# A change to a kernel

A Trainium2 kernel in raw Bass. Each change is traced through the code before it is run; then its result is given, and at the end why.

## The inputs

From the reference program:

~~~python
kernel_name = 'mk_seq_preln_d1_jaxref_r4_e22d92'
~~~

The reference program's inputs, by name, type and shape:

~~~text
L0_attn_x: float32 [4, 2048, 256]
L0_attn_mask: int32 [4, 512]
L0_attn_Wq: float32 [256, 256]
L0_attn_bq: float32 [256]
L0_attn_Wk: float32 [256, 256]
L0_attn_bk: float32 [256]
L0_attn_Wv: float32 [256, 256]
L0_attn_bv: float32 [256]
L0_attn_Wo: float32 [256, 256]
L0_attn_bo: float32 [256]
L0_ffn_router_w: float32 [8, 256]
L0_ffn_w1: float32 [8, 512, 256]
L0_ffn_b1: float32 [8, 512]
L0_ffn_w2: float32 [8, 256, 512]
L0_ffn_b2: float32 [8, 256]
~~~

## The kernel

This version passes the check below. Parts that the changes do not touch are left out, as marked.

~~~python
import math
from contextlib import ExitStack
import concourse.bass as bass
from concourse import mybir
F32, F16, BF16 = mybir.dt.float32, mybir.dt.float16, mybir.dt.bfloat16
I32, U32 = mybir.dt.int32, mybir.dt.uint32
ACT = mybir.ActivationFunctionType
ALU = mybir.AluOpType
AX = mybir.AxisListType
P = 128
B, S, D = 4, 2048, 256
H, HD = 16, 16
E, F = 8, 512
T = B * S
C = 128
STEPS = S // C
KC = D // P
VC = HD + 1
HC = H // KC
PAIRS = H // 2
STACK = 3 * 2 * HD
FC = F // P
MT = 256
# ... lines 24 to 33 left out
ROW = D + 4
TOKEN, PROB1, PROB2, FIRST = range(D, ROW)
WS = 16.0
QS = 0.5
EPS = 1e-5
DEN_EPS = 1e-6 * QS * QS
C_IDENT, C_IOTA8, C_CAPS, C_TRI8, C_TILES = 0, 128, 136, 144, 208
# ... lines 41 to 46 stand in the diff
    import numpy as np
    p = np.arange(P)
    f = np.zeros((P, C_END), np.float32)
# ... lines 50 to 60 left out
    h[:, H_ONES:] = 1
# ... lines 62 to 66 left out
def build(nc, x, wqkvo, bqk, bv, bo, rw, w1, b1, w2, b2, cf, ch, cb, out):
    qk_dram = nc.dram_tensor("qk_parts", (2, 2, 4, P, B * C), F16, kind="Internal").ap()
    xg_dram = nc.dram_tensor("expert_in", (ROWS, ROW), F32, kind="Internal").ap()
    x_steps = x.rearrange("(b i p) d -> i p b d", b=B, p=C)
    out_steps = out[0:T].rearrange("(b i p) d -> i p b d", b=B, p=C)
    with ExitStack() as ctx:
        def sem(name):
            return ctx.enter_context(nc.semaphore(name))
        def sb(name, shape, dt, where=ctx):
            return where.enter_context(nc.sbuf_tensor(name, shape, dt))
        def ps(name):
            return ctx.enter_context(nc.psum_tensor(name, [P, 512], F32))
        w1s = sb("w1s", [P, 2, E * KC, F], F16)
        was = sb("was", [P, 2, 4, KC, D], F16)
        cfs = sb("cfs", [P, C_END], F32)
        chs = sb("chs", [P, H_END], F16)
# ... lines 83 to 88 left out
        att = ExitStack()
        kst = sb("kst", [P, 2, PAIRS, B * C], F16, att)
        qst = sb("qst", [P, 2, PAIRS, 2, B * C], F16, att)
        ahl = sb("ahl", [P, 2, 2, H * C], F16, att)
        vhl = sb("vhl", [P, 2, 2, B, H * VC], F16, att)
        v = sb("v", [P, 2, B, H, VC], F32, att)
        qf = sb("qf", [P, 2, 2, B * C], F32, att)
        kf = sb("kf", [P, 2, B * C], F32, att)
        qkhl = sb("qkhl", [P, 2, 2 * KC, B * C], F16, att)
        bqks = sb("bqks", [P, 4], F32, att)
# ... lines 99 to 105 stand in the diff
        xr = sb("xr", [P, 2, B, D], F32, att)
        st1 = sb("st1", [P, B, 6], F32, att)
        mv1 = sb("mv1", [P, B, 3], F32, att)
# ... lines 109 to 115 left out
        xn = sb("xn", [P, B, D], F32, att)
        xT = sb("xT", [P, 2, KC, B * C], F16, att)
        et = sb("et", [P, 2, B * C], F32, att)
        lt = sb("lt", [P, 2, B * C], F32, att)
        kn = sb("kn", [P, B, D], F32, att)
# ... lines 121 to 123 left out
        at = sb("at", [P, D], F32, att)
        aT = sb("aT", [P, 2, KC, C], F16, att)
        x1 = sb("x1", [P, B, D], F32, att)
        xn2 = sb("xn2", [P, 2, B, ROW], F32, att)
        xn2T = sb("xn2T", [P, 2, KC, C], F32, att)
# ... lines 129 to 141 stand in the diff
        att.close()
        past = et[:].rearrange("p a n -> p (a n)")[:, 0:NS * E].rearrange("p (t e) -> p t e", e=E)
        past_rows = lt[:].rearrange("p a n -> p (a n)")[:, 0:NS * E].rearrange("p (t e) -> p t e", e=E)
# ... lines 145 to 155 left out
        w2s = sb("w2s", [P, 2, E, FC, D], F16, moe)
        w2raw = sb("w2raw", [P, E, FC, D], F32, moe)
        b2s = sb("b2s", [P, E, D], F32, moe)
        xg = sb("xg", [P, 2, 2, ROW], F32, moe)
        gT = sb("gT", [P, 2, 2, KC * MT], F16, moe)
        g = sb("g", [P, 2, FC, MT], F32, moe)
        ghl = sb("ghl", [P, 2, 2, FC, MT], F16, moe)
        yt = sb("yt", [P, 2, 2, D], F32, moe)
# ... lines 164 to 169 left out
        pF = [ps("pF0"), ps("pF1")]
        pS = [ps("pS0"), ps("pS1")]
        pO = ps("pO")
# ... lines 173 to 178 stand in the diff
        mask16 = cbs[:, B_MASK:B_MASK + C].unsqueeze(1).to_broadcast([P, 4, C])
        route_bank = lambda c, b: [pR, pS[0], pS[1], pF[0]][b] if c == STEPS + 1 else pR
        route_copy = lambda c, b: xn[:, b] if c == STEPS + 1 else xn2T[:, b % 2].rearrange("p k n -> p (k n)")
        score_bank = lambda front, n: (pS + pF)[n] if not front else pS[n % 2]
        LOGITS, POS, COUNT = KC * C, KC * C + B * E, KC * C + 2 * B * E
# ... lines 184 to 195 left out
        qst_zero, zero_col, pow_set = sem("qst_zero"), sem("zero_col"), sem("pow_set")
        pads_set, pads_out, spare_out = sem("pads_set"), sem("pads_out"), sem("spare_out")
        x_in = sem("x_in")
# ... lines 199 to 205 stand in the diff
        stack_in = [sem("stack_in0"), sem("stack_in1")]
        v_ps, v_done, v_hi, v_lo = sem("v_ps"), sem("v_done"), sem("v_hi"), sem("v_lo")
        kn_ps, kn_done = sem("kn_ps"), sem("kn_done")
        sc_ps, sc_hi, sc_lo = sem("sc_ps"), sem("sc_hi"), sem("sc_lo")
        o_ps, den_add, den_rec, at_done = sem("o_ps"), sem("den_add"), sem("den_rec"), sem("at_done")
        u_ps, ut_done, state_new = sem("u_ps"), sem("ut_done"), sem("state_new")
        aT_ps, aT_hi, aT_lo, wo_ps = sem("aT_ps"), sem("aT_hi"), sem("aT_lo"), sem("wo_ps")
# ... lines 213 to 225 stand in the diff
        def iterations(engine, body):
            body(0, 0)
# ... lines 228 to 244 left out
        rows_T = [pR, pF[0]]
        hidden = [pS, [pO, pA]]
        y_bank = [pU, pF[1]]
        def tiles(engine, body, first=-2):
# ... lines 249 to 279 left out
        def feature_rows(m, par):
            return qf[:, par, m] if m < 2 else kf[:, m - 2]
# ... lines 282 to 285 left out
        def _(sp):
            sp.dma_start(xs[:], x_steps[0]).then_inc(x_in, 16)
            sp.dma_start(cfs[:], cf).then_inc(cf_in, 16)
            sp.dma_start(bqks[:], bqk).then_inc(consts_in, 16)
            sp.dma_start(chs[:], ch).then_inc(consts_in, 16)
            sp.dma_start(bvs[:], bv.partition_broadcast(P)).then_inc(consts_in, 16)
            sp.dma_start(bos[:], bo.partition_broadcast(P)).then_inc(consts_in, 16)
# ... lines 293 to 295 left out
            def body(j, c, front=True, back=True):
# ... lines 297 to 300 left out
                if nx:
                    sp.wait_ge(xn_done, 4 * i + 4)
                    sp.dma_start(xs[:], x_steps[bass.ds(i + 1, 1)].rearrange("i p b d -> p (i b) d")).then_inc(x_in, 16)
                if ro:
                    sp.wait_ge(x1_done, 4 * r + 4)
# ... lines 306 to 312 stand in the diff
                        sp.wait_ge(qk_lo, 4 * i + 2 * t + 2)
                        if c >= 2 and t == 0:
                            sp.wait_ge(stack_in[par], 144 * (j + c // 2))
                        sp.dma_start(qk_dram[par, t].rearrange("m p n -> p m n"), qkhl[:, t]).then_inc(sent, 16)
# ... lines 317 to 319 left out
                    for t, sent in enumerate((q_out, k_out)):
# ... lines 321 to 328 left out
                        for part in range(3):
                            if t == 1:
                                src = rows[1, part // 2].rearrange("(a r) n -> r a n", r=2 * HD)
                                sp.dma_start(kst[2 * HD * part:2 * HD * (part + 1), par], src).then_inc(stack_in[par], 16)
                                continue
                            src = rows[0, part % 2].rearrange("(a e d) n -> e d a n", e=2, d=HD)
                            for e in range(2):
                                r0 = 2 * HD * part + HD * e
                                sp.dma_start(qst[r0:r0 + HD, par, :, e], src[e]).then_inc(stack_in[par], 16)
# ... lines 338 to 340 left out
                if fr and nx and c > 0:
                    sp.wait_ge(w1_lo, i + 1)
                    sp.dma_start(w1raw[:], w1[:, bass.ds(i * F + F, F)]).then_inc(w1_in, 16)
                if c == 2:
                    sp.wait_ge(pads_set, 3)
                    for n in range(E):
                        sp.dma_start(xg_dram[DUMMY + n * MT:DUMMY + (n + 1) * MT].rearrange("(s p) d -> p s d", p=P),
                                     pads[:]).then_inc(pads_out, 16)
                        sp.dma_start(out[T + (n + 1) * MT:T + (n + 2) * MT].rearrange("(s p) d -> p s d", p=P),
                                     pads[:, :, 0:D]).then_inc(spare_out, 16)
# ... lines 351 to 355 left out
                if c == STEPS:
                    for n in range(W2Q):
                        sp.wait_ge(*((sc_ps, 16 * STEPS) if n < W2Q // 2 else (o_ps, 4 * STEPS)))
                        sp.dma_start(w2raw[:, n * W2E:(n + 1) * W2E].rearrange("p e f d -> p (e f d)"),
                                     w2[:, n * W2E * FC * D:(n + 1) * W2E * FC * D]).then_inc(w2_in[n], 16)
# ... lines 361 to 364 left out
            for e in range(E):
                row = sp.value_load(tails_i[0:1, e:e + 1], min_val=0, max_val=ROWS - MT)
                sp.dma_start(xg_dram[bass.ds(row, MT)].rearrange("(s p) d -> p s d", p=P), pads[:]).then_inc(tail_out, 16)
            sp.wait_ge(tab, TAB)
            def load(j, c):
# ... lines 370 to 373 left out
                rows = [sp.value_load(table[0:1, 0, bass.ds(n, 1)], min_val=0, max_val=ROWS - size) for n in slots(j, c)]
# ... lines 375 to 382 left out
                for h, row in enumerate(rows):
                    part = xg[:, c % 2, h:h + 1] if is_split(j, c) else xg[:, c % 2]
                    sp.dma_start(part, xg_dram[bass.ds(row, size), :].rearrange("(s p) d -> p s d", p=P)).then_inc(xg_in[c % 2], 16)
# ... lines 386 to 397 stand in the diff
                s, _ = front_of(j, c - 1)
                r, _ = front_of(j, c - 2)
# ... lines 400 to 402 left out
                par, sp_ = c % 2, (c - 1) % 2
                first_s, first_r = c == 1, c == 2
                def first_transposes():
                    if c >= 1:
                        pe.wait_ge(v_done, 2 * i)
                    for b in range(B):
                        pe.wait_ge(xn_done, 4 * i + b + 1)
                        for k in range(KC):
                            mm = nc.tensor.transpose(pF[k][:, b * C:(b + 1) * C], xn[:, b, k * P:(k + 1) * P], ident)
                            if b == B - 1:
                                mm.then_inc(xT_ps, 1)
                def x_transposes(k):
                    if k == 0:
                        pe.wait_ge(xn_done, 4 * i + 4)
                    if c >= 1:
                        pe.wait_ge(v_done, 2 * i - 1 + k)
                    for b in range(B):
                        mm = nc.tensor.transpose(pF[k][:, b * C:(b + 1) * C], xn[:, b, k * P:(k + 1) * P], ident)
                    mm.then_inc(xT_ps, 1)
                def project(m):
# ... lines 423 to 430 left out
                    split3(pF[m % 2][:], lambda a, k: was[:, a, w, k, k0:k0 + P], lambda a, k: xT[:, a, k], KC,
                           ((0, 0), (1, 0), (0, 1)), (xT_lo, 2 * i + 2) if m == 0 else None).then_inc(qk_ps, 1)
                def values(n):
# ... lines 434 to 436 left out
                    for b in (2 * n, 2 * n + 1):
                        mm = split3(pF[n][:, (b % 2) * D:(b % 2 + 1) * D], lambda a, k: xT[:, a, k, b * C:(b + 1) * C],
                                    lambda a, k: was[:, a, 2, k], KC)
                    mm.then_inc(v_ps, 1)
                def k_rows(n):
                    if n == 0:
                        pe.wait_ge(qk_f, 4 * s + 4)
                        if not first_s:
# ... lines 445 to 447 left out
                    for b in (2 * n, 2 * n + 1):
                        for k in range(KC):
                            c0 = (b % 2) * D + k * P
                            mm = nc.tensor.transpose(pU[:, c0:c0 + P], kf[:, k, b * C:(b + 1) * C], ident)
                    mm.then_inc(kn_ps, 1)
                def scores(b, n):
# ... lines 454 to 458 left out
                    elif not (first_s and 4 * b + n < 2):
# ... lines 460 to 462 left out
                    for e in range(2):
                        pr = 2 * n + e
                        mm = nc.tensor.matmul(o[:, e * 2 * C:(e + 1) * 2 * C], kst[0:STACK, sp_, pr, b * C:(b + 1) * C],
                                              qst[0:STACK, sp_, pr, :, b * C:(b + 1) * C], start=False, stop=(e == 1),
                                              skip_group_check=True)
                    mm.then_inc(sc_ps, 1)
                def attend(b):
                    g = 4 * s + b
                    if first_s:
# ... lines 472 to 474 left out
                    if not (first_s and b == 0):
# ... lines 476 to 481 left out
                    for h in range(H):
                        for a, b_ in ((0, 0), (0, 1), (1, 0)):
                            mm = nc.tensor.matmul(pO[:, h * VC:(h + 1) * VC], ahl[:, b % 2, a, h * C:(h + 1) * C],
                                                  vhl[:, sp_, b_, b, h * VC:(h + 1) * VC], start=False,
                                                  stop=(h == H - 1 and a == 1), skip_group_check=True)
                    mm.then_inc(o_ps, 1)
                    pe.wait_ge(kn_done, 2 * s + 2)
                    if not (first_s and b == 0):
                        pe.wait_ge(ut_done, g)
                    for k in range(KC):
                        mm = nc.tensor.matmul(pU[:, k * HC * VC:(k + 1) * HC * VC], kn[:, b, k * P:(k + 1) * P],
                                              v[:, sp_, b, k * HC:(k + 1) * HC].rearrange("p h c -> p (h c)"), start=True, stop=True)
                    mm.then_inc(u_ps, 1)
                def out_transpose(s, b):
                    g = 4 * s + b
                    pe.wait_ge(at_done, g + 1)
                    for k in range(KC):
                        mm = nc.tensor.transpose(pA[:, k * C:(k + 1) * C], at[:, k * P:(k + 1) * P], ident)
                    mm.then_inc(aT_ps, 1)
                def out_project(s, b):
                    g = 4 * s + b
# ... lines 503 to 509 stand in the diff
                    if b == 0 and not first_r:
                        pe.wait_ge(slot_done, r)
                    for k in range(KC):
                        mm = nc.tensor.transpose(route_bank(c, b)[:, k * C:(k + 1) * C], xn2[:, c % 2, b, k * P:(k + 1) * P], ident)
                    mm.then_inc(xn2T_ps, 1)
                def route_logits(b):
                    g = 4 * r + b
                    pe.wait_ge(xn2T_done, g + 1)
                    for k in range(KC):
                        mm = nc.tensor.matmul(pR[:, LOGITS + b * E:LOGITS + (b + 1) * E],
                                              route_copy(c, b)[:, k * C:(k + 1) * C], rws[:, k],
                                              start=(k == 0), stop=(k == KC - 1))
                    mm.then_inc(lg_ps, 1)
                def route_positions():
                    pe.wait_ge(cnt_done, q + 1)
                    o = pR[:, POS:POS + B * E]
                    nc.tensor.matmul(o, chs[:, H_TRI:H_TRI + P], cnt[:].rearrange("p b e -> p (b e)"), start=True, stop=False,
                                     skip_group_check=True)
                    for d in range(1, B):
                        nc.tensor.matmul(o[:, d * E:], chs[:, H_ONES:H_ONES + P],
                                         cnt[:, 0:B - d].rearrange("p b e -> p (b e)"), start=False, stop=False,
                                         skip_group_check=True)
                    for d in range(B):
                        mm = nc.tensor.matmul(pR[:, COUNT:COUNT + E], chs[:, H_ONES:H_ONES + P], cnt[:, d], start=False,
                                              stop=(d == B - 1), skip_group_check=True)
                    mm.then_inc(pos_ps, 1)
# ... lines 536 to 635 left out
            def tile(j, c):
                t, th = front_of(j, c)
                def hidden_layer():
# ... lines 639 to 646 left out
                    for f in range(FC):
                        for h, e in enumerate(experts):
                            c0 = h * P
                            mm = split3(hidden[p1][f // 2][:, (f % 2) * MT + c0:(f % 2) * MT + c0 + width],
# ... lines 651 to 654 left out
                def turn():
# ... lines 656 to 658 left out
                    for k in range(KC):
                        for s in range(halves(j, c + 2)):
                            mm = nc.tensor.transpose(rows_T[c % 2][:, k * MT + s * P:k * MT + (s + 1) * P],
                                                     xg[:, c % 2, s, k * P:(k + 1) * P], ident)
                    mm.then_inc(gt_ps, 1)
                def second_layer():
# ... lines 665 to 670 left out
                    for s in range(halves(j, c)):
                        e = experts[s % len(experts)]
                        mm = split3(y_bank[c % 2][:, s * D:(s + 1) * D], lambda a, f: ghl[:, c % 2, a, f, s * P:(s + 1) * P],
# ... lines 674 to 688 left out
        def _(act):
# ... lines 690 to 701 left out
            def weight_high(w):
                nc.scalar.activation(was[:, 0, w], raw.rearrange("p (w k n) -> p w k n", w=4, k=KC)[:, w], ACT.Copy,
                                     scale=WS).then_inc(wsplit_hi, 1)
# ... lines 705 to 711 left out
            def body(j, c, front=True, back=True):
# ... lines 713 to 718 left out
                par = c % 2
# ... lines 720 to 735 left out
                def feature_in(m):
# ... lines 737 to 740 left out
                    nc.scalar.activation(e_, pF[m % 2][:], ACT.Relu, bias=negb[:, m:m + 1], scale=-1.0 / WS).then_inc(qk_neg, 1)
                    nc.scalar.activation(l_, pF[m % 2][:], ACT.Relu, bias=linb[:, m:m + 1], scale=QS / WS).then_inc(qk_lin, 1)
                def feature_exp(m):
                    e_ = et[:, m % 2]
                    act.wait_ge(qk_neg, 8 * i + 2 * m + 1)
                    nc.scalar.activation(e_, e_, ACT.Exp, bias=cfs[:, C_LN:C_LN + 1], scale=-1.0).then_inc(qk_neg, 1)
# ... lines 747 to 749 left out
                def qk_high(m):
# ... lines 751 to 753 left out
                    nc.scalar.activation(qkhl[:, m // 2, m % KC], feature_rows(m, par), ACT.Copy).then_inc(qk_hi, 1)
                def v_high(i=i):
                    par = 0 if c == 1 and front else c % 2
# ... lines 757 to 759 left out
                    nc.scalar.activation(vhl[:, par, 0].rearrange("p b n -> p (b n)"),
                                         v[:, par].rearrange("p b h c -> p (b h c)"), ACT.Copy).then_inc(v_hi, 1)
                def row_copy(b):
# ... lines 763 to 766 left out
                    nc.scalar.activation(route_copy(c, b), route_bank(c, b)[:, 0:KC * C],
                                         ACT.Copy).then_inc(xn2T_done, 1)
                def out_hi(s, b):
                    g = 4 * s + b
                    act.wait_ge(aT_ps, g + 1)
                    nc.scalar.activation(aT[:, 0].rearrange("p k n -> p (k n)"), pA[:, 0:KC * C], ACT.Copy).then_inc(aT_hi, 1)
                def w1_high(i=i):
                    act.wait_ge(w1_in, 16 * i + 16)
                    nc.scalar.activation(w1s[:, 0, bass.ds(i, 1)].rearrange("p i f -> p (i f)"), w1raw[:], ACT.Copy,
                                         scale=WS).then_inc(w1_hi, 1)
# ... lines 777 to 779 left out
                if c == 0:
                    for w in range(1, 4):
# ... lines 782 to 787 stand in the diff
                    out_hi(r, 3)
                if bk:
                    score_hi(0, 1)
# ... lines 791 to 798 stand in the diff
                if fr and c >= 2:
                    w1_high()
# ... lines 801 to 870 left out
            def w2_high(n):
                act.wait_ge(w2_in[n], 16)
                nc.scalar.activation(w2s[:, 0, n * W2E:(n + 1) * W2E].rearrange("p e f d -> p (e f d)"),
                                     w2raw[:, n * W2E:(n + 1) * W2E].rearrange("p e f d -> p (e f d)"), ACT.Copy,
                                     scale=WS).then_inc(w2_hi, 1)
# ... lines 876 to 878 left out
            def tile(j, c):
                t, _ = front_of(j, c)
                p1 = (c + 1) % 2
                def gelus():
# ... lines 883 to 886 left out
                    for f in range(FC):
                        act.wait_ge(h_ps, 2 * t + 3 + f // 2)
                        for h, e in enumerate(experts):
                            c0 = (f % 2) * MT + h * P
                            nc.scalar.activation(g[:, p1, f, h * P:h * P + width], hidden[p1][f // 2][:, c0:c0 + width], ACT.Gelu,
                                                 bias=b1s[:, bass.ds(e * FC + f, 1)], scale=1.0 / WS).then_inc(gelu, 1)
# ... lines 893 to 914 left out
        def _(dve):
# ... lines 916 to 936 left out
            def norm1_shift(i, first=False):
# ... lines 938 to 940 left out
                V.scalar_tensor_tensor(sh1[:], mv1[:, :, 0], -1.0, rs1[:], ALU.mult, ALU.mult).then_inc(ln1_sh, 1)
            def body(j, c, front=True, back=True):
# ... lines 943 to 948 left out
                par, sp_, rp, qp = c % 2, (c - 1) % 2, c % 2, (c - 3) % 2
                def score_lo(b, n):
                    dve.wait_ge(sc_hi, 16 * s + 4 * b + n + 1)
                    cols = slice(n * 4 * C, (n + 1) * 4 * C)
                    V.scalar_tensor_tensor(ahl[:, b % 2, 1, cols], score_bank(fr, n)[:], 0.0, ahl[:, b % 2, 0, cols], ALU.max,
                                           ALU.subtract).then_inc(sc_lo, 1)
                def x_lo(k):
                    dve.wait_ge(xT_hi, 2 * i + k + 1)
                    V.tensor_tensor(xT[:, 1, k], pF[k][:], xT[:, 0, k], ALU.subtract).then_inc(xT_lo, 1)
                def norm2_apply(b):
                    if b == 0:
                        dve.wait_ge(ln2_rs, r + 1)
                        if c >= 4:
                            dve.wait_ge(scat_out[rp], 128 * rh)
                    V.scalar_tensor_tensor(xn2[:, rp, b, 0:D], x1[:, b], mv2[:, b, 0:1], rs2[:, b:b + 1].to_broadcast([P, D]),
                                           ALU.subtract, ALU.mult).then_inc(xn2_done, 1)
                def attention(b):
# ... lines 966 to 968 left out
                    V.tensor_scalar(rden[:, 0], o[:, :, HD], DEN_EPS, None, ALU.add).then_inc(den_add, 1)
                    dve.wait_ge(den_add, g + 1)
                    V.reciprocal(rden[:, 1], rden[:, 0]).then_inc(den_rec, 1)
# ... lines 972 to 974 left out
                    V.tensor_tensor(at[:].rearrange("p (h c) -> p h c", c=HD), o[:, :, 0:HD],
                                    rden[:, 1].unsqueeze(2).to_broadcast([P, H, HD]), ALU.mult).then_inc(at_done, 1)
                def state_part(b):
# ... lines 978 to 981 left out
                    V.tensor_tensor(ut[:, b % 2], pU[:, 0:KC * HC * VC], block_mask, ALU.mult).then_inc(ut_done, 1)
                def out_lo(s, b):
                    g = 4 * s + b
                    dve.wait_ge(aT_hi, g + 1)
                    V.tensor_tensor(aT[:, 1].rearrange("p k n -> p (k n)"), pA[:, 0:KC * C], aT[:, 0].rearrange("p k n -> p (k n)"),
# ... lines 987 to 995 stand in the diff
                    V.scalar_tensor_tensor(x1[:, b], pA[:, D:2 * D], 1.0 / WS, xr[:, buffer, b], ALU.mult, ALU.add).then_inc(x1_done, 1)
                    stats2(s, b)
                def values(n):
# ... lines 999 to 1001 left out
                    V.scalar_tensor_tensor(v[:, par, 2 * n:2 * n + 2, :, 0:HD],
                                           pF[n][:].rearrange("p (b h c) -> p b h c", b=2, h=H), 1.0 / WS,
                                           bvs[:].rearrange("p (h c) -> p h c", h=H).unsqueeze(1).to_broadcast([P, 2, H, HD]),
                                           ALU.mult, ALU.add).then_inc(v_done, 1)
                links = [0]
                def link(step, ins):
                    links[0] = links[0] % RT + 1
                    ins.then_inc(rt, 1)
                    dve.wait_ge(rt, RT * step + links[0])
                def router():
                    links[0] = 0
                    dve.wait_ge(lg_ps, 4 * r + 4)
                    link(r, V.tensor_copy(lg[:].rearrange("p b e -> p (b e)"), pR[:, LOGITS:LOGITS + B * E]))
                    carry_wait(dve)
                    for b in range(B):
                        ins = V.max(mx[:, b], lg[:, b])
                    link(r, ins)
# ... lines 1019 to 1047 stand in the diff
                        V.tensor_reduce(cur[:, qp], sel[:].rearrange("p b t e -> p (b t) e"), AX.X, ALU.add).then_inc(slot_done, 1)
                    link(q, V.tensor_tensor(base[:], pR[:, COUNT:COUNT + E], base[:], ALU.add))
                    assert links[0] == RT, links
                def w1_low(i=i):
                    dve.wait_ge(w1_hi, i + 1)
                    V.scalar_tensor_tensor(w1s[:, 1, bass.ds(i, 1)].rearrange("p i f -> p (i f)"), w1raw[:], WS,
                                           w1s[:, 0, bass.ds(i, 1)].rearrange("p i f -> p (i f)"), ALU.mult, ALU.subtract).then_inc(w1_lo, 1)
                def feature(m):
# ... lines 1056 to 1059 left out
                    V.tensor_tensor(feature_rows(m, par), et[:, m % 2], lt[:, m % 2], ALU.add).then_inc(qk_f, 1)
                def low(m):
                    dve.wait_ge(qk_hi, 4 * i + m + 1)
                    V.tensor_tensor(qkhl[:, m // 2, KC + m % KC], feature_rows(m, par), qkhl[:, m // 2, m % KC], ALU.subtract).then_inc(qk_lo, 1)
                if fr:
                    x_lo(0)
                    x_lo(1)
# ... lines 1067 to 1072 stand in the diff
                    if c == 0:
                        norm1_shift(1)
                        attention_weight(2)
# ... lines 1076 to 1089 left out
                    if c == 1:
                        w1_low(0)
# ... lines 1092 to 1130 left out
                else:
# ... lines 1132 to 1140 left out
                        norm2_apply(2)
                        norm2_apply(3)
                    if bk:
# ... lines 1144 to 1151 stand in the diff
                    state_part(1)
# ... lines 1153 to 1158 stand in the diff
                    out_lo(s, 1)
                    score_lo(2, 2)
                    score_lo(2, 3)
# ... lines 1162 to 1182 left out
                if c == 1:
                    w1_low()
# ... lines 1185 to 1193 left out
            V.tensor_scalar(negb[:], bqks[:], -1.0, None, ALU.mult).then_inc(bias_prep, 1)
            V.tensor_scalar(linb[:], bqks[:], QS, None, ALU.mult).then_inc(bias_prep, 1)
            raw = kst[:].bitcast(F32).rearrange("p a b c -> p (a b c)")[:, 0:4 * KC * D].rearrange("p (w k n) -> p w k n", w=4, k=KC)
            def attention_weight(w):
                dve.wait_ge(wsplit_hi, w + 1)
                V.scalar_tensor_tensor(was[:, 1, w], raw[:, w], WS, was[:, 0, w], ALU.mult, ALU.subtract).then_inc(wsplit_lo, 1)
            attention_weight(0)
            def w2_low(n):
                dve.wait_ge(w2_hi, n + 1)
                lot = lambda x: x.rearrange("p e f d -> p (e f d)")
                V.scalar_tensor_tensor(lot(w2s[:, 1, n * W2E:(n + 1) * W2E]), lot(w2raw[:, n * W2E:(n + 1) * W2E]), WS,
# ... lines 1205 to 1261 left out
            def tile(j, c):
                t, th = front_of(j, c)
                if is_tile(j, c + 2):
# ... lines 1265 to 1267 left out
                    V.tensor_tensor(*low_high, ALU.subtract).then_inc(gt_lo, 1)
                if is_tile(j, c + 1):
# ... lines 1270 to 1272 left out
                    V.tensor_tensor(ghl[:, p1, 1, :, 0:n], g[:, p1, :, 0:n], ghl[:, p1, 0, :, 0:n], ALU.subtract).then_inc(g_lo, 1)
                if is_tile(j, c + 2):
# ... lines 1275 to 1278 left out
                    for h, n in enumerate(ns):
                        mine = tile_expert[:, bass.ds(n, 1)]
                        rows = slice(h, h + 1) if is_split(j, c + 2) else slice(0, 2)
                        V.scalar_tensor_tensor(either[:, 0, rows], xg[:, c % 2, rows, FIRST], mine, xg[:, c % 2, rows, PROB1], ALU.is_equal,
                                               ALU.mult).then_inc(which, 1)
                        V.scalar_tensor_tensor(either[:, 1, rows], xg[:, c % 2, rows, FIRST], mine, xg[:, c % 2, rows, PROB2], ALU.not_equal,
                                               ALU.mult).then_inc(which, 1)
                    n = halves(j, c + 2)
                    V.tensor_copy(row_token[:, bass.ds(t + 2, 1), 0:n].rearrange("p t s -> p (t s)"), xg[:, c % 2, 0:n, TOKEN])
                    dve.wait_ge(which, which_of(j, c + 2))
                    V.tensor_tensor(row_prob[:, bass.ds(t + 2, 1), 0:n].rearrange("p t s -> p (t s)"), either[:, 0, 0:n], either[:, 1, 0:n],
                                    ALU.add).then_inc(meta, 1)
                if is_tile(j, c):
                    experts = [dve.value_load(table[0:1, 1, bass.ds(n, 1)], min_val=0, max_val=E - 1) for n in slots(j, c)]
# ... lines 1293 to 1297 left out
                    for h, e in enumerate(experts):
                        rows, n = (slice(h, h + 1), 1) if is_split(j, c) else (slice(0, 2), 2)
                        V.scalar_tensor_tensor(yt[:, c % 2, rows], y_bank[c % 2][:].rearrange("p (s d) -> p s d", s=2)[:, rows], 1.0 / WS,
                                               b2s[:, bass.ds(e, 1)].to_broadcast([P, n, D]), ALU.mult, ALU.add).then_inc(y_biased, 1)
                    dve.wait_ge(y_biased, biased_of(j, c))
                    for s in range(halves(j, c)):
                        weight = row_prob[:, bass.ds(t, 1), s:s + 1].rearrange("p t s -> p (t s)")
                        V.tensor_scalar(yt[:, c % 2, s], yt[:, c % 2, s], weight, None, ALU.mult).then_inc(y_done, 1)
            tiles(dve, tile)
        @block.gpsimd
        def _(pool):
            G = nc.gpsimd
# ... lines 1310 to 1318 stand in the diff
                r, _ = front_of(j, c - 2)
                q, qh = front_of(j, c - 3)
                fr, bk, ro, sc = front and real(j, c), back and real(j, c - 1), real(j, c - 2), real(j, c - 3)
                nx = front and real(j, c + 1)
                par, sp_, qp = c % 2, (c - 1) % 2, (c - 3) % 2
                def feature(m):
# ... lines 1325 to 1330 left out
                    G.tensor_tensor(feature_rows(m, par), et[:, m % 2], lt[:, m % 2], ALU.add).then_inc(qk_f, 1)
                def low(m):
                    pool.wait_ge(qk_hi, 4 * i + m + 1)
                    G.tensor_tensor(qkhl[:, m // 2, KC + m % KC], feature_rows(m, par), qkhl[:, m // 2, m % KC], ALU.subtract).then_inc(qk_lo, 1)
                def state_add(b):
# ... lines 1336 to 1339 left out
                    G.tensor_tensor(sb_, sb_, ut[:, b % 2], ALU.add).then_inc(state_new, 1)
                def scatter(b):
# ... lines 1342 to 1344 left out
                    for t in range(2):
                        G.indirect_dma_start(xg_dram, bass.IndirectOffsetOnAxis(ap=cur[:, qp, 2 * b + t:2 * b + t + 1], axis=0),
                                             xn2[:, qp, b], None).then_inc(scat_out[qp], 16)
                def v_low(i=i):
                    par = 0 if c == 1 and front else c % 2
                    pool.wait_ge(v_hi, i + 1)
                    G.tensor_tensor(vhl[:, par, 1].rearrange("p b n -> p (b n)"), v[:, par].rearrange("p b h c -> p (b h c)"),
                                    vhl[:, par, 0].rearrange("p b n -> p (b n)"), ALU.subtract).then_inc(v_lo, 1)
                if fr and c < 2:
                    if c == 0:
# ... lines 1355 to 1362 stand in the diff
                if ro:
                    rstd(r, ve2, rs2, ln2_ve, ln2_rs)
# ... lines 1365 to 1378 left out
                    scatter(0)
                if bk:
# ... lines 1381 to 1388 stand in the diff
                    state_add(2)
                if sc:
# ... lines 1391 to 1395 left out
                if c == 2:
                    pool.wait_ge(pads_set, 3)
                    for n in range(2):
                        G.dma_start(out[T + n * P:T + (n + 1) * P], pads[:, n, 0:D]).then_inc(added[n], ADDED0)
            G.memset(lg[:, 0, 0:B], -0.5).then_inc(pow_set, 1)
            pool.wait_ge(ones_set, 5)
            G.memset(qst[:, 0].bitcast(F32).rearrange("p a b c -> p (a b c)"), 0.0).then_inc(qst_zero, 1)
# ... lines 1403 to 1407 left out
            def tile(j, c):
# ... lines 1409 to 1411 left out
                if not is_split(j, c):
                    even, odd = [pool.value_load(settled[0:1, n, bass.ds(t - SPLIT, 1)], min_val=added_of(0, SPLIT - 2 + n),
# ... lines 1414 to 1422 left out
                G.tensor_copy(to_token[:, c % 2, 0:n], row_token[:, bass.ds(t, 1), 0:n].rearrange("p t s -> p (t s)")).then_inc(token_copy, 1)
# ... lines 1424 to 1470 left out
~~~

## The check

Each version is built for the chip and then run in the instruction-level simulator with its race detector on. The run must end, and the outputs must be finite and agree with the reference within bounds. A version can fail by a data race, a semaphore race, a deadlock, NaN or inf, wrong values, a read of memory that it has not written, or a refusal by the build. The simulator fills memory that was never written with NaN and refuses most reads of bytes that still belong to an earlier tile.

## Change 1, to the kernel above

~~~diff
--- before.py
+++ after.py
@@ -41,6 +41,7 @@
 C_POW, C_LN, C_PAD = 280, 284, 285
 PADS = 2 * (E + 1)
 C_TOKEN, C_END = C_PAD + PADS, C_PAD + PADS + STEPS * B
+BR = 32
 H_TRI, H_ONES, H_END = 0, 128, 256
 B_IDENT, B_MASK, B_BLOCK, B_END = 0, P, P + C, P + C + KC * HC * VC
 def constants():
@@ -99,7 +100,7 @@
         negb = sb("negb", [P, 4], F32, att)
         linb = sb("linb", [P, 4], F32, att)
         bvs = sb("bvs", [P, D], F32, att)
-        bos = sb("bos", [P, D], F32, att)
+        boh = sb("boh", [2 * BR, D], F16, att)
         rws = sb("rws", [P, KC, E], F32, att)
         w1raw = sb("w1raw", [P, F], F32, att)
         xs = sb("xs", [P, B, D], F32, att)
@@ -129,13 +130,11 @@
         lg = sb("lg", [P, B, E], F32, att)
         mx = sb("mx", [P, B, 8], F32, att)
         ix = sb("ix", [P, B, 8], U32, att)
-        ixf = sb("ixf", [P, B, 2], F32, att)
-        pd = sb("pd", [P, 3, B], F32, att)
-        one_exp = sb("one_exp", [P, B, 2], F32, att)
+        pd = sb("pd", [P, B], F32, att)
+        one_exp = sb("one_exp", [P, B, 3], F32, att)
         oh = sb("oh", [P, B, 2, E], F32, att)
         cnt = sb("cnt", [P, B, E], F16, att)
         base = sb("base", [P, E], F32, att)
-        pos = sb("pos", [P, B, E], F32, att)
         sel = sb("sel", [P, B, 2, E], F32, att)
         cur = sb("cur", [P, 2, 2 * B], I32, att)
         tails_i = sb("tails_i", [1, E], I32, att)
@@ -173,6 +172,9 @@
         pA = ps("pA")
         pU = ps("pU")
         pR = ps("pR")
+        bos = at
+        ixf = pR[:, 336:336 + 2 * B].rearrange("p (b t) -> p b t", b=B)
+        pos = pR[:, 352:352 + B * E].rearrange("p (b e) -> p b e", b=B)
         ident = cfs[:, C_IDENT:C_IDENT + P]
         block_mask = cbs[:, B_BLOCK:B_END]
         ident16 = cbs[:, B_IDENT:B_IDENT + P]
@@ -199,7 +201,7 @@
         ln1_st, ln1_mv, ln1_ve, ln1_rs = sem("ln1_st"), sem("ln1_mv"), sem("ln1_ve"), sem("ln1_rs")
         ln1_sh = sem("ln1_sh")
         ln2_st, ln2_mv, ln2_ve, ln2_rs = sem("ln2_st"), sem("ln2_mv"), sem("ln2_ve"), sem("ln2_rs")
-        xn_done, xr_in, xr_done = sem("xn_done"), sem("xr_in"), sem("xr_done")
+        xn_done, xr_in, bo_hi, bo_lo = sem("xn_done"), [sem("xr_in0"), sem("xr_in1")], sem("bo_hi"), sem("bo_lo")
         xT_ps, xT_hi, xT_lo = sem("xT_ps"), sem("xT_hi"), sem("xT_lo")
         qk_ps, qk_neg, qk_lin, qk_f = sem("qk_ps"), sem("qk_neg"), sem("qk_lin"), sem("qk_f")
         qk_hi, qk_lo, q_out, k_out = sem("qk_hi"), sem("qk_lo"), sem("q_out"), sem("k_out")
@@ -213,13 +215,13 @@
         x1_done, x1_out = sem("x1_done"), sem("x1_out")
         xn2_done, xn2T_ps, xn2T_done, lg_ps = sem("xn2_done"), sem("xn2T_ps"), sem("xn2T_done"), sem("lg_ps")
         rt = sem("rt")
-        top_gap, top_exp = sem("top_gap"), sem("top_exp")
+        top_exp = sem("top_exp")
         cnt_done, pos_ps = sem("cnt_done"), sem("pos_ps")
         slot_done, base_set = sem("slot_done"), sem("base_set")
         scat_out = [sem("scat_out0"), sem("scat_out1")]
         tail_done, tail_out, tab = sem("tail_done"), sem("tail_out"), sem("tab")
         TAB = 30
-        RT = 10
+        RT = 11
         def front_of(j, c):
             return 2 * j + c, j + c // 2
         END = STEPS + 3
@@ -306,7 +308,7 @@
                     sp.dma_start(out_steps[bass.ds(r, 1)].rearrange("i p b d -> p (i b) d"), x1[:]).then_inc(x1_out, 16)
                 if fr:
                     par = c % 2
-                    sp.dma_start(xr[:, par], x_steps[bass.ds(i, 1)].rearrange("i p b d -> p (i b) d")).then_inc(xr_in, 16)
+                    sp.dma_start(xr[:, par], x_steps[bass.ds(i, 1)].rearrange("i p b d -> p (i b) d")).then_inc(xr_in[par], 16)
                     rows = qk_dram[par].rearrange("t (h k) p n -> t h (k p) n", h=2)
                     def send(t, sent):
                         sp.wait_ge(qk_hi, 4 * i + 2 * t + 2)
@@ -386,12 +388,12 @@
             tiles(sp, load, 0)
         @block.tensor
         def _(pe):
-            def split3(out, lhs, rhs, n, parts=((0, 0), (0, 1), (1, 0)), low_wait=None):
+            def split3(out, lhs, rhs, n, parts=((0, 0), (0, 1), (1, 0)), low_wait=None, go_on=False):
                 terms = [(a, b_, k) for a, b_ in parts for k in range(n)]
                 for t, (a, b_, k) in enumerate(terms):
                     if low_wait and t == 2 * n:
                         pe.wait_ge(*low_wait)
-                    mm = nc.tensor.matmul(out, lhs(a, k), rhs(b_, k), start=(t == 0), stop=(t == len(terms) - 1))
+                    mm = nc.tensor.matmul(out, lhs(a, k), rhs(b_, k), start=(t == 0 and not go_on), stop=(t == len(terms) - 1))
                 return mm
             def body(j, c, front=True, back=True):
                 i, _ = front_of(j, c)
@@ -503,7 +505,10 @@
                     pe.wait_ge(aT_lo, g + 1)
                     if not (first_s and b == 0):
                         pe.wait_ge(x1_done, g)
-                    split3(pA[:, D:2 * D], lambda a, k: aT[:, a, k], lambda a, k: was[:, a, 3, k], KC).then_inc(wo_ps, 1)
+                    if first_s and b == 0:
+                        pe.wait_ge(bo_lo, 1)
+                    nc.tensor.matmul(pA[:, D:2 * D], chs[0:2 * BR, H_ONES:H_ONES + P], boh[:], start=True, stop=False)
+                    split3(pA[:, D:2 * D], lambda a, k: aT[:, a, k], lambda a, k: was[:, a, 3, k], KC, go_on=True).then_inc(wo_ps, 1)
                 def route_transpose(b):
                     g = 4 * r + b
                     pe.wait_ge(xn2_done, g + 1)
@@ -782,6 +787,7 @@
                         weight_high(w)
                     act.wait_ge(cf_in, 16)
                     act.wait_ge(consts_in, CONSTS)
+                    nc.scalar.activation(boh[:], bos[0:2 * BR], ACT.Copy, scale=WS / BR).then_inc(bo_hi, 1)
                 if bk:
                     score_hi(0, 0)
                 if ro:
@@ -791,8 +797,9 @@
                 if turn_k:
                     kn_rows(0)
                 if sc:
-                    act.wait_ge(top_gap, q + 1)
-                    nc.scalar.activation(one_exp[:, :, 1], pd[:, 0], ACT.Exp).then_inc(top_exp, 1)
+                    act.wait_ge(rt, RT * q + 2)
+                    for b in range(B):
+                        nc.scalar.activation(one_exp[:, b, 1:2], mx[:, b, 0:1], ACT.Exp, bias=mx[:, b, 1:2], scale=-1.0).then_inc(top_exp, 1)
                 if c == STEPS + 1:
                     w2_high(0)
                     w2_high(1)
@@ -987,9 +994,10 @@
                                     ALU.subtract).then_inc(aT_lo, 1)
                 def residual(s, b, buffer):
                     g = 4 * s + b
+                    s_par, s_half = (c - 1) % 2, j + (c - 1) // 2
                     dve.wait_ge(wo_ps, g + 1)
                     if b == 0:
-                        dve.wait_ge(xr_done, s + 1)
+                        dve.wait_ge(xr_in[s_par], 16 * (s_half + 1))
                         if c >= 2:
                             dve.wait_ge(x1_out, 16 * s)
                             dve.wait_ge(xn2_done, 4 * s)
@@ -1019,29 +1027,30 @@
                     carry_wait(dve)
                     for b in range(B):
                         ins = V.max_index(ix[:, b], mx[:, b], lg[:, b])
-                    V.scalar_tensor_tensor(pd[:, 0], mx[:, :, 1], 1.0, mx[:, :, 0], ALU.mult, ALU.subtract).then_inc(top_gap, 1)
                     link(r, ins)
-                    link(r, V.tensor_reduce(ixf[:], ix[:, :, 0:2].unsqueeze(3), AX.X, ALU.add))
+                    link(r, V.tensor_reduce(ixf, ix[:, :, 0:2].unsqueeze(3), AX.X, ALU.add))
                     link(r, V.tensor_tensor(oh[:].rearrange("p b t e -> p (b t) e"),
                                             cfs[:, C_IOTA8:C_IOTA8 + E].unsqueeze(1).to_broadcast([P, 2 * B, E]),
-                                            ixf[:].rearrange("p b t -> p (b t)").unsqueeze(2).to_broadcast([P, 2 * B, E]), ALU.is_equal))
-                    V.tensor_tensor(cnt[:], oh[:, :, 0], oh[:, :, 1], ALU.add).then_inc(cnt_done, 1)
+                                            ixf.rearrange("p b t -> p (b t)").unsqueeze(2).to_broadcast([P, 2 * B, E]), ALU.is_equal))
+                    with nc.allow_low_precision("0 or 1"):
+                        V.tensor_reduce(cnt[:], oh[:].rearrange("p b t e -> p b e t"), AX.X, ALU.add).then_inc(cnt_done, 1)
+                    V.tensor_reduce(xn2[:, rp, :, FIRST], ixf[:, :, 0:1], AX.X, ALU.add).then_inc(rt, 1)
+                    links[0] += 1
                 def row_data():
-                    links[0] = 5
+                    links[0] = 6
                     V.tensor_reduce(xn2[:, qp, :, TOKEN], cfs[:, bass.ds(q * B + C_TOKEN, B)].unsqueeze(2), AX.X, ALU.add)
-                    V.tensor_reduce(xn2[:, qp, :, FIRST], ixf[:, :, 0:1], AX.X, ALU.add)
-                    dve.wait_ge(top_exp, q + 1)
-                    link(q, V.tensor_reduce(pd[:, 1], one_exp[:], AX.X, ALU.add))
-                    link(q, V.reciprocal(pd[:, 2], pd[:, 1]))
-                    V.tensor_reduce(xn2[:, qp, :, PROB1], pd[:, 2].unsqueeze(2), AX.X, ALU.add)
-                    V.scalar_tensor_tensor(xn2[:, qp, :, PROB2], pd[:, 2], 1.0, one_exp[:, :, 1], ALU.mult, ALU.mult)
+                    dve.wait_ge(top_exp, 4 * q + 4)
+                    link(q, V.tensor_reduce(pd[:], one_exp[:, :, 0:2], AX.X, ALU.add))
+                    link(q, V.reciprocal(one_exp[:, :, 2], pd[:]))
+                    V.tensor_reduce(xn2[:, qp, :, PROB1], one_exp[:, :, 2:3], AX.X, ALU.add)
+                    V.tensor_reduce(xn2[:, qp, :, PROB2], one_exp[:, :, 1:3], AX.X, ALU.mult)
                 def router_slots():
                     dve.wait_ge(pos_ps, q + 1)
                     if c == 3:
                         dve.wait_ge(base_set, 1)
-                    link(q, V.tensor_tensor(pos[:], pR[:, POS:POS + B * E].rearrange("p (b e) -> p b e", b=B),
+                    link(q, V.tensor_tensor(pos, pR[:, POS:POS + B * E].rearrange("p (b e) -> p b e", b=B),
                                             base[:].unsqueeze(1).to_broadcast([P, B, E]), ALU.add))
-                    link(q, V.tensor_tensor(sel[:], oh[:], pos[:].unsqueeze(2).to_broadcast([P, B, 2, E]), ALU.mult))
+                    link(q, V.tensor_tensor(sel[:], oh[:], pos.unsqueeze(2).to_broadcast([P, B, 2, E]), ALU.mult))
                     if c >= 5:
                         dve.wait_ge(scat_out[qp], 128 * qh)
                     with nc.allow_low_precision("whole numbers below 2**24"):
@@ -1067,6 +1076,8 @@
                 if fr and c < 2:
                     if c == 0:
                         attention_weight(1)
+                        dve.wait_ge(bo_hi, 1)
+                        V.scalar_tensor_tensor(boh[BR:2 * BR], bos[BR:2 * BR], WS / BR, boh[BR:2 * BR], ALU.mult, ALU.subtract).then_inc(bo_lo, 1)
                         norm1_stats(1)
                         norm_moments(1, st1, mv1, ve1, (ln1_st, ln1_mv, ln1_ve))
                     feature(0)
@@ -1144,8 +1155,6 @@
                         score_lo(1, 3)
                 if bk:
                     residual(s, 0, sp_)
-                if fr and c >= 2:
-                    w1_low()
                 if bk:
                     score_lo(2, 0)
                     attention(1)
@@ -1153,6 +1162,8 @@
                 left = c == 1 and not front
                 if nx or left:
                     norm1_stats(i + 1)
+                if fr and c >= 2:
+                    w1_low()
                 if bk:
                     score_lo(2, 1)
                 if bk:
@@ -1310,9 +1321,6 @@
             def rstd(i, ve, rs, made, done, power=cfs[:, C_POW:C_POW + B]):
                 pool.wait_ge(made, i + 1)
                 G.tensor_tensor(rs[:], ve[:], power, ALU.pow).then_inc(done, 1)
-            def add_bo(i, c):
-                pool.wait_ge(xr_in, 16 * i + 16)
-                G.tensor_tensor(xr[:, c % 2], xr[:, c % 2], bos[:].unsqueeze(1).to_broadcast([P, B, D]), ALU.add).then_inc(xr_done, 1)
             def body(j, c, front=True, back=True):
                 i, _ = front_of(j, c)
                 s, _ = front_of(j, c - 1)
@@ -1355,8 +1363,6 @@
                         rstd(1, ve1, rs1, ln1_ve, ln1_rs)
                     else:
                         v_low(0)
-                        add_bo(0, 0)
-                        add_bo(1, 1)
                     return
                 if fr:
                     feature(0)
@@ -1381,8 +1387,6 @@
                     state_add(1)
                 if sc:
                     scatter(1)
-                if fr and c >= 2:
-                    add_bo(i, c)
                 if sc:
                     scatter(2)
                 if bk:
~~~

### Trace

1. Hunks in order.
   - `BR = 32` is new. `bos` loses its own SBUF tensor and `boh` [64, 256] F16 arrives.
   - `ixf` and `pos` leave SBUF, `pd` shrinks to [P, B], and `one_exp` grows to three columns.
   - `bos = at`. `ixf` becomes pR columns 336:344 and `pos` becomes pR columns 352:384.
   - `xr_in` is split by parity. `xr_done` and `top_gap` go, `bo_hi` and `bo_lo` come, and RT goes from 10 to 11.
   - SP increments `xr_in[par]`.
   - `split3` gains `go_on`, and `out_project` gains a bias matmul into pA 256:512.
   - ACT writes `boh` and does four exps straight from `mx`.
   - DVE: `residual` waits on `xr_in`, the router and `row_data` are rewritten, `boh` low is written, and `w1_low` moves.
   - Pool loses `add_bo`.

2. Bias arithmetic. ACT writes `boh[:]` = fp16(bo * 16/32) on 64 rows, and DVE replaces rows 32:64 by 0.5*bo minus that high part. The ones matmul with K = 64 gives 32*hi + 32*lo = 16*bo, and `residual` multiplies by 1/WS. The value is right. Both SBUF inputs of the DVE instruction start at partition 32, the same quadrant. The matmul's operands lie in SBUF and its output in PSUM, which is legal.

3. Does the group in pA accumulate? The bias matmul has `start=True` and covers columns 256:512. The six terms that follow have `t == 0 and not go_on` false, so they add where the bits are set. Per the Trainium skill's PSUM page, start clears the bits of the bank and not the data, so `aT` data in columns 0:256 stays. The next transpose there has its own start. This closes.

4. Who writes `at` under the name `bos`? SP loads `bos[:]` with a consts_in increment. ACT waits `consts_in, CONSTS` before the boh write, DVE waits `bo_hi, 1`, and PE waits `bo_lo, 1` before the first bias matmul. The first write of `at` by `attention` comes later on DVE, after the low part. `chs` is covered through the same chain. No gap shows.

5. `xr_in` counts. Step 1 has s = 0: parity 0, target 16. Step 2 has s = 1: parity 1, `s_half = 0`, target 16. Step 3 has s = 2: parity 0, target 32. Step 16 has s = 15: parity 1, half 7, target 128. Each buffer gets eight loads, so all counts meet. Can a load overwrite `xr[par]` early? SP waits `x1_done, 4 * r + 4` with r = i - 2 before it, which is the last residual of that buffer. That also orders increments of one semaphore against the wait.

6. rt counts. The router makes lg 1, max 2, max_index 3, ixf 4, oh 5, and the manual FIRST increment 6. `row_data` sets `links[0] = 6`, then pd 7 and reciprocal 8. The slots make pos 9 and sel 10, and base makes 11 = RT. The assertion holds. ACT waits `RT * q + 2`, which is max finished.

7. Can `mx` be overwritten while ACT reads it? The router of tile q + 1 follows `row_data` of q on DVE, since rt values must rise in that order, and `row_data` waits `top_exp, 4 * q + 4`. All four exps are done by then. The activation computes exp(mx1 - mx0), which is right. The product over `one_exp[:, :, 1:3]` is exp times reciprocal, also right. Column 0 keeps its ones; its setter is left out.

8. `w1_low` moves behind `norm1_stats(i + 1)`. That needs x_in, whose DMA SP issues at the top of the same body after `xn_done`, before it waits `w1_lo`. No cycle appears.

9. FIRST is now written to `xn2[:, rp]` during the router. `norm2_apply(0)` already waited `scat_out[rp]` for that buffer, and the transposes read only columns below D. The cnt reduction to F16 stands inside `allow_low_precision`. The oh, pos and sel instructions each have one PSUM tensor input, and PSUM writes are fp32. These are legal.

10. pR columns: logits 256:288, positions 288:320, counts 320:328, ixf 336:344, pos 352:384. Bytes do not overlap, but all lie in one 2 KiB bank, and the Trainium skill's PSUM page states that two engines on one bank and quadrant collide even at disjoint columns. So every ixf and pos access must be ordered with PE writes of pR.

11. pos: DVE writes it after `pos_ps, q + 1`, reads it in sel, and then increments `slot_done`. The next `route_transpose(0)` waits `slot_done, r`, with r = q + 1. The pos accesses are ordered.

12. ixf: written after `lg_ps, 4 * r + 4` and read by oh before cnt. Is every read finished before PE returns? The order is `V.tensor_reduce(cnt[:], ...).then_inc(cnt_done, 1)` and then `V.tensor_reduce(xn2[:, rp, :, FIRST], ixf[:, :, 0:1], ...).then_inc(rt, 1)`. The second reads pR after the increment. `route_positions` waits only `cnt_done, q + 1` and then writes pR 288:328 on all partitions. Before the change only `oh` was read for cnt, and ixf was in SBUF.

13. Does something else on PE cover that read? In a middle trip, the PE body of the next step has waits such as `xT_lo` that may depend on later DVE work; where the call stands is left out. In the last trip, c = 18, front, back and ro are not real and q = 15 is. The last router ran at c = 17, after `route_logits(3)`. The printed function then needs `cnt_done` 16 alone. Its matmuls can start as the FIRST read runs on the same bank. The FIRST increment brings rt to 171, and the only rt waits printed are on DVE and ACT. The call site is left out, so an extra wait there cannot be excluded, yet no printed line supplies one.

14. Weighing. Bias, counts, exps and the xr split close. The place met first is the bank conflict in pR between the FIRST reduction and the position matmuls, most exposed at the final step. The forecast is a race report, with some doubt from the unprinted call site.

Verdict before the run: it fails with a data race (chance of passing: 35 in 100).

### Result

The version failed with a data race.

~~~text
PsumBankConflict: PSUM bank conflict (core 0): PE WRITE(pR) and the earlier DVE READ(pR) both use PSUM bank 7, partitions 0-31, and nothing orders them: the earlier instruction is DVE instruction #1466 and engine PE is only synchronized with DVE instructions through #1465.
Prior Instruction I-15895 : DVE TensorReduce out=[dt.float32@xn2_set+1299:[[2080, 128], [260, 4]]] in=[dt.float32@pR_set+336:[[512, 128], [2, 4], [1, 1]]] op=AluOpType.add axis=AxisListType.X  update:S[rt]++1
Current Instruction I-8121 :  PE Matmult wait:S[cnt_done]>=16 out=[dt.float32@pR_set+288:[[512, 128], [1, 32]]] in=[dt.float16@cnt_set:[[32, 128], [1, 32]], dt.float16@chs_set:[[256, 128], [1, 128]]] start_tensor_calc=True stop_tensor_calc=False tile_size=(128, 128) tile_position=(0, 0) 
~~~

## Trying a fix

Step 12 found it: the DVE TensorReduce reading `pR_set+336` (`ixf`) is #1466, while `cnt_done>=16` orders the PE Matmult into `pR_set+288` only after #1465, the `cnt` reduction. The last `ixf` read must precede the `cnt_done` increment; swapping the two supplies that.

~~~diff
--- before.py
+++ after.py
@@ -1033,8 +1033,8 @@
                                             cfs[:, C_IOTA8:C_IOTA8 + E].unsqueeze(1).to_broadcast([P, 2 * B, E]),
                                             ixf.rearrange("p b t -> p (b t)").unsqueeze(2).to_broadcast([P, 2 * B, E]), ALU.is_equal))
+                    V.tensor_reduce(xn2[:, rp, :, FIRST], ixf[:, :, 0:1], AX.X, ALU.add).then_inc(rt, 1)
+                    links[0] += 1
                     with nc.allow_low_precision("0 or 1"):
                         V.tensor_reduce(cnt[:], oh[:].rearrange("p b t e -> p b e t"), AX.X, ALU.add).then_inc(cnt_done, 1)
-                    V.tensor_reduce(xn2[:, rp, :, FIRST], ixf[:, :, 0:1], AX.X, ALU.add).then_inc(rt, 1)
-                    links[0] += 1
                 def row_data():
                     links[0] = 6
~~~

`cnt_done` now rises on the DVE instruction after the FIRST reduction, so PE is synchronized past the last `ixf` read before it writes `pR`. The `rt` count stays 6 at the end of the router and 11 in all, and no space changes. `cnt` still follows the wait on `oh`. The remaining risk is a second fault hidden behind the last position matmuls, likely in the expert phase, whose tensors reuse the shifted attention memory. Chance of passing: 85 in 100.

The patched version passed the check.

The run confirms that the reordered reduction passes the whole check, and that no second fault showed; the patched version was not run on a chip. The patch cures the fault and keeps all of the change. The position matmuls now also wait for the FIRST reduction. Another place to mend would be `route_positions`, with a further PE wait on `rt` for `RT * q + 6`; that was not run.

## Why change 1 failed

The deciding rule is on the Trainium skill's PSUM page: two engines must be kept apart by bank and quadrant, not by address. Before the change `ixf` lay in SBUF, so a read of it after the `cnt_done` increment touched no bank that PE writes.

A run on a chip could go wrong: an overlap raises `PSUM_COLLISION`, and a colliding reader mostly gets wrong data, here the FIRST column. Whether the two overlap in time on a chip was not tested.

The trace in hindsight. The forecast was right, by the real cause. Step 12 decided it, and step 13 picked the final step, where q + 1 = 16. Recounted: RT * 15 + 6 = 171, ACT's wait is 167, the loads give 16, 16, 32 and 128, and the links end at 11. Step 13 rested on the left-out call site of `route_positions`; the message settles that no other wait covered the FIRST read there. Whether a middle trip also lacked cover stays open. The trace named no second fault, and the patched version showed none.

To carry over. When a scratch buffer moves from SBUF into a PSUM bank that TensorE also writes, list every read and write of it and check that a wait orders each with TensorE's writes to that bank and quadrant. For an access before a matmul, the matmul must wait on an increment made by that access or by a later compute instruction of the same engine, or be ordered behind the access by some other wait. Disjoint columns in the bank give no protection.
